# A change to a kernel

A Trainium2 kernel in raw Bass. Each change is traced through the code before it is run; then its result is given, and at the end why.

## The inputs

From the reference program:

~~~python
kernel_name = 'mk_gnn_preln_d4_gnn_r8_1c03f0'
~~~

The reference program's inputs, by name, type and shape:

~~~text
x: float32 [12500, 64]
src: int32 [200000]
dst: int32 [200000]
edge_attr_32: float32 [200000, 32]
edge_type_16: int32 [200000]
L0_gnn_weight: float32 [16, 64, 64]
L0_gnn_h_bias: float32 [64]
L0_gnn_loop_weight: float32 [64, 64]
L1_gnn_W: float32 [64, 128]
L1_gnn_b: float32 [64]
L2_gnn_W1: float32 [160, 128]
L2_gnn_b1: float32 [128]
L2_gnn_W2: float32 [128, 64]
L2_gnn_b2: float32 [64]
L2_gnn_Wn: float32 [64, 64]
L2_gnn_bn: float32 [64]
L3_gnn_u: float32 [256, 64]
L3_gnn_W1: float32 [96, 128]
L3_gnn_b1: float32 [128]
L3_gnn_W2: float32 [192, 64]
L3_gnn_b2: float32 [64]
~~~

## The kernel

This version passes the check below. Parts that the changes do not touch are left out, as marked.

~~~python
from contextlib import ExitStack
import concourse.bass as bass
from concourse import mybir
F32 = mybir.dt.float32
BF16 = mybir.dt.bfloat16
I32 = mybir.dt.int32
ALU = mybir.AluOpType
ACT = mybir.ActivationFunctionType
AX = mybir.AxisListType
DVE_ENGINE = mybir.EngineType.DVE
SP_ENGINE = mybir.EngineType.SP
ACT_ENGINE = mybir.EngineType.Activation
PE_ENGINE = mybir.EngineType.PE
P = 128
D = 64
FE = 32
H = 128
RELS = 16
DEG = D + FE
N = 12500
E = 200000
KW = 7
BLK = P * KW
NB = -(-N // BLK)
NPAD = NB * BLK
ACC_W = NPAD + P
PAIRS = NB // 2
TILES = 4
GE = P * TILES
PER = 8
SLOTS = 4
ITERS = -(-E // (GE * PER))
G = ITERS * PER
CH = -(-G // P)
PAD_DST = -1000000.0
MAX_PASSES = -(-N // P)
EPS = 1e-5
assert NB % 2 == 0 and GE == 512
def gnn_program(nc, x, src, dst, edge_attr, edge_type, w_rel, b_rel, w_loop, w_sum, b_sum,
                w1_mlp, b1_mlp, w2_mlp, b2_mlp, wn_mlp, bn_mlp, w1_lin, b1_lin, w2_lin, b2_lin, out):
    rel_table = nc.dram_tensor("rel_table", [NPAD * RELS, D], F32).ap()
    h1_table = nc.dram_tensor("h1_table", [NPAD, D], F32).ap()
    snd_table = nc.dram_tensor("snd_table", [NPAD, H], F32).ap()
    rcv_table = nc.dram_tensor("rcv_table", [ACC_W, H], F32).ap()
    h3_table = nc.dram_tensor("h3_table", [NPAD, D], F32).ap()
    with ExitStack() as ctx:
        def sb(name, shape, dt=F32, scope=ctx):
            return scope.enter_context(nc.sbuf_tensor(name, shape, dt))
        held = []
        def sem(name):
            held.append(nc.alloc_semaphore(name=name))
            return held[-1]
        def end_phase():
            nc.clear_and_free_semaphores(held)
            held.clear()
            nc.all_engine_barrier()
        xs = sb("xs", [P, NB, KW * D])
        acc = sb("acc", [P, ACC_W])
        rel_dst = sb("rel_dst", [P, (G + PER) * TILES])
        idx_src = sb("idx_src", [P, (G + PER) * TILES], I32)
        idx_rel = sb("idx_rel", [P, (G + PER) * TILES], I32)
# ... lines 62 to 66 left out
        ident = sb("ident", [P, P])
# ... lines 68 to 84 left out
        env = locals()
        env["own_weights"] = [None, wc1, wc2, wc3, None]
        env["sum_weights"] = [wp0, wp1, wp2, wp3a]
        env["tables"] = [rel_table, h1_table, (snd_table, rcv_table), h3_table, None]
        for layer in range(4):
            layer_phase(nc, sem, layer, env)
            if layer < 3:
                end_phase()
def setup(nc, sem, env):
    x, src, dst, edge_type = env["x"], env["src"], env["dst"], env["edge_type"]
    xs, ident, iota, ident_bf = env["xs"], env["ident"], env["iota"], env["ident_bf"]
    wc1, wc2, wc3, wp0, w0_parts = env["wc1"], env["wc2"], env["wc3"], env["wp0"], env["w0_parts"]
    schedule = env["schedule"]
    wp1, wp2, wp3a, wp3b = env["wp1"], env["wp2"], env["wp3a"], env["wp3b"]
    w_edge, acc, base_row, passes = env["w_edge"], env["acc"], env["base_row"], env["passes"]
    zeroed = sem("setup_zeroed")
    const_ready = sem("setup_const_ready")
    edges_loaded = sem("setup_edges_loaded")
    loaded = sem("setup_loaded")
    everything = sem("setup_everything")
    chain = sem("setup_chain")
    bad_ready = sem("setup_bad_ready")
    bad_summed = sem("setup_bad_summed")
    lists_ready = sem("setup_lists_ready")
    ready_made = sem("setup_ready_made")
    turned = sem("setup_turned")
    evacuated = sem("setup_evacuated")
    with ExitStack() as scope:
        def sb(name, shape, dt=F32):
            return scope.enter_context(nc.sbuf_tensor(name, shape, dt))
        raw_dst = sb("raw_dst", [P, CH, GE], I32)
        raw_src = sb("raw_src", [P, CH, GE], I32)
        raw_typ = sb("raw_typ", [P, CH, GE], I32)
        dst_f = sb("dst_f", [P, CH, GE])
        src_f = sb("src_f", [P, CH, GE])
        row_f = sb("row_f", [P, CH, GE])
        off_f = sb("off_f", [P, CH, GE])
        real = sb("real", [P, CH, GE])
        bad = sb("bad", [P, CH, GE])
        first = sb("first", [P, CH])
        base_f = sb("base_f", [P, CH])
        any_bad = sb("any_bad", [P, 1])
        fast = sb("fast", [P, 1])
        ones = sb("ones", [P, P])
        part = sb("part", [P, 1])
        w_sum_raw = sb("w_sum_raw", [D, 2 * D])
        w0 = sb("w0", [P, D + RELS * D])
        base_wide = sb("base_wide", [P, CH, NB])
        block_end = sb("block_end", [P, 1])
        iteration = sb("iteration", [NB, G])
        touched = sb("touched", [NB, G])
        ready = sb("ready", [NB, 1])
        turn_ps = [scope.enter_context(nc.psum_tensor(f"turn_ps{i}", [P, 512], F32)) for i in range(4)]
        row_ps = scope.enter_context(nc.psum_tensor("row_ps", [P, 512], F32))
        sum_ps = scope.enter_context(nc.psum_tensor("sum_ps", [P, 512], F32))
        w_ps = scope.enter_context(nc.psum_tensor("w_ps", [P, 512], F32))
        full_rows = E // (P * GE) * P * GE
        tail_rows = (E - full_rows) // GE
        tail_edges = E - full_rows - tail_rows * GE
        full_blocks = N // BLK
        tail_parts = (N - full_blocks * BLK) // KW
        tail_nodes = N - full_blocks * BLK - tail_parts * KW
        lists = [(env["rel_dst"], off_f), (env["idx_src"], src_f), (env["idx_rel"], row_f)]
        with nc.Block() as block:
            @block.gpsimd
            def _(pool):
                nc.gpsimd.memset(raw_dst[:, CH - 1, :], int(PAD_DST)).then_inc(zeroed, 1)
                nc.gpsimd.memset(raw_src[:, CH - 1, :], 0).then_inc(zeroed, 1)
                nc.gpsimd.memset(raw_typ[:, CH - 1, :], 0).then_inc(zeroed, 1)
                nc.gpsimd.memset(xs[:, NB - 1, :], 0.0).then_inc(zeroed, 1)
                nc.gpsimd.memset(w_edge[:, :], 0.0).then_inc(zeroed, 1)
                nc.gpsimd.memset(wc2[:, :], 0.0).then_inc(zeroed, 1)
                nc.gpsimd.memset(wp1[:, :], 0.0).then_inc(zeroed, 1)
                nc.gpsimd.iota(iota[:, :], [[1, P]], base=0, channel_multiplier=0,
                               allow_small_or_imprecise_dtypes=True).then_inc(const_ready, 1)
                nc.gpsimd.iota(part[:, :], [[0, 1]], base=0, channel_multiplier=1,
                               allow_small_or_imprecise_dtypes=True).then_inc(const_ready, 1)
                nc.gpsimd.iota(block_end[:, :], [[0, 1]], base=BLK, channel_multiplier=BLK,
                               allow_small_or_imprecise_dtypes=True).then_inc(const_ready, 1)
                nc.gpsimd.iota(iteration[:, :].rearrange("b (i g) -> b i g", g=PER), [[1, ITERS], [0, PER]],
                               base=1, channel_multiplier=0,
                               allow_small_or_imprecise_dtypes=True).then_inc(const_ready, 1)
                nc.gpsimd.memset(ones[:, :], 1.0).then_inc(const_ready, 1)
            @block.sync
            def _(sp):
                loads = []
                sp.wait_ge(zeroed, 7)
                for raw, edges in ((raw_dst, dst), (raw_src, src), (raw_typ, edge_type)):
                    loads.append((raw[:, 0:CH - 1, :],
                                  edges[0:full_rows].rearrange("(c g e) -> g c e", g=P, e=GE)))
                    loads.append((raw[0:tail_rows, CH - 1, :],
                                  edges[full_rows:full_rows + tail_rows * GE].rearrange("(g e) -> g e", e=GE)))
                    loads.append((raw[tail_rows:tail_rows + 1, CH - 1, 0:tail_edges],
                                  edges[E - tail_edges:E].rearrange("(a e) -> a e", a=1)))
                for to, of in loads:
                    sp.dma_start(to, of).then_inc(edges_loaded, 16)
                loads = []
                n0 = full_blocks * BLK
                loads.append((xs[:, 0:full_blocks, :],
                              x[0:n0, :].rearrange("(b p k) f -> p b (k f)", p=P, k=KW)))
                loads.append((xs[0:tail_parts, full_blocks, :],
                              x[n0:n0 + tail_parts * KW, :].rearrange("(p k) f -> p (k f)", k=KW)))
                loads.append((xs[tail_parts:tail_parts + 1, full_blocks, 0:tail_nodes * D],
                              x[N - tail_nodes:N, :].rearrange("(a k) f -> a (k f)", a=1)))
                bias = lambda b: b.rearrange("(a f) -> a f", a=1)
                for half in range(2):
                    rows = w0[half * D:(half + 1) * D, :]
                    loads.append((rows[:, 0:D], env["w_loop"]))
                    loads.append((rows[:, D:].rearrange("i (r o) -> i r o", r=RELS),
                                  env["w_rel"].rearrange("r i o -> i r o")))
                loads.append((wp0[D:D + 1, 0:D], bias(env["b_rel"])))
                loads.append((w_sum_raw[:, :], env["w_sum"]))
                loads.append((wc1[D:D + 1, :], bias(env["b_sum"])))
                loads.append((wc2[0:D, 0:D], env["wn_mlp"]))
                loads.append((wc2[0:D, D:D + H], env["w1_mlp"][0:D, :]))
                loads.append((wc2[0:D, D + H:], env["w1_mlp"][D:2 * D, :]))
                loads.append((wc2[D:D + 1, 0:D], bias(env["bn_mlp"])))
                loads.append((wc2[D:D + 1, D + H:], bias(env["b1_mlp"])))
                for u in range(TILES):
                    loads.append((w_edge[FE * u:FE * u + FE, H * u:H * u + H], env["w1_mlp"][2 * D:, :]))
                loads.append((wp2[:, :], env["w2_mlp"]))
                loads.append((wc2[DEG:DEG + 1, 0:D], bias(env["b2_mlp"])))
                loads.append((wc3[0:D, :], env["w2_lin"][0:D, :]))
                loads.append((wc3[D:D + 1, :], bias(env["b2_lin"])))
                loads.append((wp3a[0:D + FE, :], env["w1_lin"]))
                loads.append((wp3a[D + FE:D + FE + 1, :], bias(env["b1_lin"])))
                loads.append((wp3b[:, :], env["w2_lin"][D:, :]))
                for to, of in loads:
                    sp.dma_start(to, of).then_inc(loaded, 16)
                sp.wait_ge(loaded, 16 * len(loads))
                sp.sem_inc(everything, 1)
            @block.vector
            def _(dve):
                done = [0]
                def link(ins):
                    done[0] += 1
                    ins.then_inc(chain, 1)
                    dve.wait_ge(chain, done[0])
                dve.wait_ge(const_ready, 5)
                link(nc.vector.tensor_scalar(ident[:, :], iota[:, :], part[:, 0:1], None, ALU.is_equal))
                link(nc.vector.tensor_copy(ident_bf[:, :], ident[:, :]))
                dve.wait_ge(edges_loaded, 9 * 16)
                nc.vector.tensor_copy(src_f[:, :, :], raw_src[:, :, :])
                nc.vector.tensor_copy(dst_f[:, :, :], raw_dst[:, :, :])
                link(nc.vector.tensor_copy(row_f[:, :, :], raw_typ[:, :, :]))
                link(nc.vector.scalar_tensor_tensor(out=row_f[:, :, :], in0=src_f[:, :, :],
                                                    scalar=float(RELS), in1=row_f[:, :, :],
                                                    op0=ALU.mult, op1=ALU.add))
                link(nc.vector.tensor_scalar(base_f[:, :], dst_f[:, :, 0], 0.0, float(N - 1), ALU.is_lt,
                                             ALU.mult))
                link(nc.vector.scalar_tensor_tensor(out=first[:, :], in0=dst_f[:, :, 0], scalar=0.0,
                                                    in1=base_f[:, :], op0=ALU.max, op1=ALU.add))
                def spread(t):
                    return t[:, :].unsqueeze(2).to_broadcast([P, CH, GE])
                nc.vector.tensor_scalar(real[:, :, :], dst_f[:, :, :], 0.0, None, ALU.is_ge)
                link(nc.vector.tensor_tensor(off_f[:, :, :], dst_f[:, :, :], spread(first), ALU.subtract))
                link(nc.vector.scalar_tensor_tensor(out=real[:, :, :], in0=off_f[:, :, :], scalar=0.0,
                                                    in1=real[:, :, :], op0=ALU.is_lt, op1=ALU.mult))
                link(nc.vector.scalar_tensor_tensor(out=bad[:, :, :], in0=off_f[:, :, :], scalar=float(P),
                                                    in1=real[:, :, :], op0=ALU.is_ge, op1=ALU.add))
                nc.vector.tensor_reduce(any_bad[:, :], bad[:, :, :], AX.XY, ALU.max).then_inc(bad_ready, 1)
                dve.wait_ge(bad_summed, 1)
                link(nc.vector.tensor_scalar(fast[:, :], sum_ps[:, 0:1], 0.0, None, ALU.is_equal))
                nc.vector.tensor_scalar(passes[:, :], fast[0:1, :], float(1 - MAX_PASSES), float(MAX_PASSES),
                                        ALU.mult, ALU.add)
                link(nc.vector.tensor_scalar(base_f[:, :], first[:, :], fast[:, 0:1], None, ALU.mult))
                link(nc.vector.tensor_copy(base_wide[:, :, :],
                                           base_f[:, :].unsqueeze(2).to_broadcast([P, CH, NB])))
                nc.vector.tensor_tensor(off_f[:, :, :], dst_f[:, :, :], spread(base_f),
                                        ALU.subtract).then_inc(lists_ready, 1)
                dve.wait_ge(everything, 1)
                link(nc.vector.tensor_copy(w0_parts[:, 0, :], w0[:, :]))
                link(nc.vector.tensor_tensor(w0[:, :], w0[:, :], w0_parts[:, 0, :], ALU.subtract))
                link(nc.vector.tensor_copy(w0_parts[:, 1, :], w0[:, :]))
                nc.vector.tensor_tensor(w0_parts[0:D, 2, :], w0[0:D, :], w0_parts[0:D, 1, :], ALU.subtract)
                nc.vector.tensor_copy(w0_parts[D:P, 2, :], w0_parts[D:P, 0, :])
                nc.vector.tensor_copy(wp0[0:D, :], ident[0:D, 0:D])
                dve.wait_ge(turned, len(lists) * CH + 1)
                link(nc.vector.tensor_copy(base_row[:, :], row_ps[0:1, 0:CH * P]))
                nc.vector.memset(base_row[:, G:G + PER], P)
                link(nc.vector.scalar_tensor_tensor(out=touched[:, :], in0=row_ps[0:NB, 0:G],
                                                    scalar=block_end[0:NB, 0:1], in1=iteration[:, :],
                                                    op0=ALU.is_lt, op1=ALU.mult))
                nc.vector.tensor_reduce(ready[:, :], touched[:, :], AX.X, ALU.max).then_inc(ready_made, 1)
                dve.wait_ge(turned, len(lists) * CH + 3)
                nc.vector.tensor_copy(wc1[0:D, :], w_ps[0:D, 0:D])
                nc.vector.tensor_copy(wp1[0:D, 0:D], w_ps[0:D, D:2 * D])
                nc.vector.memset(wp1[DEG:DEG + 1, D:D + 1], 1.0)
                nc.vector.memset(schedule[:, 0:1], 0)
                dve.wait_ge(turned, len(lists) * CH + 4)
                nc.vector.tensor_copy(schedule[:, 1:NB + 1], sum_ps[0:1, 64:64 + NB])
            @block.tensor
            def _(pe):
                pe.wait_ge(bad_ready, 1)
                nc.tensor.matmul(sum_ps[:, 0:1], ones[:, :], any_bad[:, :], start=True,
                                 stop=True).then_inc(bad_summed, 1)
                pe.wait_ge(lists_ready, 1)
                for a, (_, laid) in enumerate(lists):
                    for c in range(CH):
                        n = a * CH + c
                        if n >= 4:
                            pe.wait_ge(evacuated, n - 3)
                        view = laid[:, c, :].rearrange("g (p u) -> g u p", u=TILES)
                        for u in range(TILES):
                            last = nc.tensor.transpose(turn_ps[n % 4][:, u * P:(u + 1) * P], view[:, u, :],
                                                       ident[:, :])
                        last.then_inc(turned, 1)
                for c in range(CH):
                    last = nc.tensor.matmul(row_ps[0:NB, c * P:(c + 1) * P], base_wide[:, c, :], ident[:, :],
                                            start=True, stop=True)
                last.then_inc(turned, 1)
                pe.wait_ge(everything, 1)
                for half in range(2):
                    nc.tensor.transpose(w_ps[0:D, half * D:(half + 1) * D],
                                        w_sum_raw[:, half * D:(half + 1) * D],
                                        ident[0:D, 0:D]).then_inc(turned, 1)
                pe.wait_ge(ready_made, 1)
                nc.tensor.matmul(sum_ps[0:1, 64:64 + NB], ready[:, :], ident[0:NB, 0:NB], start=True,
                                 stop=True).then_inc(turned, 1)
            @block.scalar
            def _(act):
                for n in range(len(lists) * CH):
                    to, c = lists[n // CH][0], n % CH
                    groups = min(P, G - c * P)
                    act.wait_ge(turned, n + 1)
                    turned_lists = turn_ps[n % 4][:, :].rearrange("p (u g) -> p u g", u=TILES)
                    if c == 0:
                        nc.scalar.activation(
                            to[:, G * TILES:(G + PER) * TILES].rearrange("p (g u) -> p u g", u=TILES),
                            turned_lists[:, :, 0:PER], ACT.Copy, bias=float(-P) if n == 0 else 0.0)
                    nc.scalar.copy(
                        to[:, c * GE:c * GE + groups * TILES].rearrange("p (g u) -> p u g", u=TILES),
                        turned_lists[:, :, 0:groups]).then_inc(evacuated, 1)
def first_nodes(nc, sem, xs, w0_parts, table, ident):
    step = sem("first_step")
    var_ready = sem("first_var_ready")
    std_ready = sem("first_std_ready")
    h_ready = sem("first_h_ready")
    turn_begun = sem("first_turn_begun")
    turned = sem("first_turned")
    high_ready = sem("first_high_ready")
    copy_begun = sem("first_copy_begun")
    high_copied = sem("first_high_copied")
    low_ready = sem("first_low_ready")
    own_ready = sem("first_own_ready")
    own_added = sem("first_own_added")
    rows_ready = sem("first_rows_ready")
    rows_copied = sem("first_rows_copied")
    stored = [sem(f"first_stored{k}") for k in range(KW)]
    STEPS = 11
    NORM_STEPS = 8
    with ExitStack() as scope:
        def sb(n, shape, dt=F32):
            return scope.enter_context(nc.sbuf_tensor("first_" + n, shape, dt))
        def ps(n, shape):
            return scope.enter_context(nc.psum_tensor("first_" + n, shape, F32))
# ... lines 341 to 347 left out
        rest = sb("rest", [P, BLK])
        rows = [sb(f"rows{k}", [P, RELS * D]) for k in range(KW)]
        own_ps = ps("own_ps", [P, 512])
        ht_ps = ps("ht_ps", [P, 1024])
        row_ps = [ps(f"row_ps{i}", [P, 1024]) for i in range(2)]
        with nc.Block() as block:
            @block.tensor
            def _(pe):
                pe.sem_inc(turned, 2)
                pe.sem_inc(own_ready, 1)
                pe.sem_inc(rows_ready, 2 * KW)
                def turn(b, s):
                    pe.wait_ge(h_ready, b + 1)
                    pe.wait_ge(low_ready, b + 1)
                    pe.sem_inc(turn_begun, 1)
                    for k in range(KW):
                        last = nc.tensor.transpose(ht_ps[0:D, k * P:(k + 1) * P], h[s][:, k, :], ident[:, :])
                    last.then_inc(turned, 1)
                def products(b, s, more):
                    def project(to, k, c0, c1):
                        nodes = slice(k * P, (k + 1) * P)
                        nc.tensor.matmul(to, ht_ab[s][:, nodes], w0_parts[:, 0, c0:c1], start=True,
                                         stop=False)
                        nc.tensor.matmul(to, ht_ab[s][:, nodes], w0_parts[:, 1, c0:c1], start=False,
                                         stop=False)
                        return nc.tensor.matmul(to, ht_ac[s][:, nodes], w0_parts[:, 2, c0:c1],
                                                start=False, stop=True)
                    pe.wait_ge(low_ready, b + 2)
                    pe.wait_ge(high_copied, b + 1)
                    pe.wait_ge(own_added, b + 1)
                    for k in range(KW):
                        last = project(own_ps[:, k * D:(k + 1) * D], k, 0, D)
                    last.then_inc(own_ready, 1)
                    for k in range(KW):
                        if k == 3 and more:
                            turn(b + 1, 1 - s)
                        slot = (s * KW + k) % 2
                        pe.wait_ge(rows_copied, b * KW + k + 1)
                        for c in range(0, RELS * D, 512):
                            last = project(row_ps[slot][:, c:c + 512], k, D + c, D + c + 512)
                        last.then_inc(rows_ready, 1)
                turn(0, 0)
                with pe.Fori(0, PAIRS - 1) as q:
                    for s in range(2):
                        products(q * 2 + s, s, True)
                products(NB - 2, 0, True)
                products(NB - 1, 1, False)
            @block.scalar
            def _(act):
                act.sem_inc(rows_copied, 2)
                def root(b):
                    act.wait_ge(var_ready, b + 1)
                    nc.scalar.activation(rstd[:, :], rstd[:, :], ACT.Sqrt).then_inc(std_ready, 1)
                def first_part(b, s):
                    act.wait_ge(rows_ready, (b + 1) * KW)
                    act.wait_ge(turned, b + 3)
                    nc.scalar.copy(ht_ab[s][0:D, :], ht_ps[0:D, 0:BLK]).then_inc(high_ready, 1)
                def copy_rows(b, s, more):
                    for k in range(KW):
                        if k == 1 and more:
                            root(b + 1)
                        if k == 3 and more:
                            first_part(b + 1, 1 - s)
                        slot = (s * KW + k) % 2
                        act.wait_ge(rows_ready, b * KW + k + 1 + 2 * KW)
                        act.wait_ge(stored[k], 16 * b + 16)
                        nc.scalar.copy(rows[k][:, :], row_ps[slot][:, :]).then_inc(rows_copied, 1)
                root(0)
                first_part(0, 0)
                with act.Fori(0, PAIRS - 1) as q:
                    for s in range(2):
                        copy_rows(q * 2 + s, s, True)
                copy_rows(NB - 2, 0, True)
                copy_rows(NB - 1, 1, False)
            @block.gpsimd
            def _(pool):
                with pool.Fori(0, PAIRS) as q:
                    for s in range(2):
                        b = q * 2 + s
                        pool.wait_ge(high_ready, b + 1)
                        pool.wait_ge(rows_ready, (b + 1) * KW)
                        pool.sem_inc(copy_begun, 1)
                        nc.gpsimd.tensor_copy(ht_ac[s][0:D, :], ht_ab[s][0:D, :]).then_inc(high_copied, 1)
            @block.vector
            def _(dve):
                dve.sem_inc(own_added, 1)
                dve.sem_inc(low_ready, 1)
                def linker(at):
                    done = [0]
                    def link(ins):
                        done[0] += 1
                        ins.then_inc(step, 1)
                        dve.wait_ge(step, at + done[0])
                    return link
                def normalise(b, s, at):
                    xb = xs[:, bass.ds(b, 1), :].rearrange("p a (k f) -> p (a k) f", k=KW)
                    link = linker(at)
                    norm_steps(nc, link, xb, mean[:, :], rstd[:, :], xc, sq)
                    dve.sem_inc(var_ready, 1)
                    dve.wait_ge(std_ready, b + 1)
                    link(nc.vector.reciprocal(rstd[:, :], rstd[:, :]))
                    dve.wait_ge(turned, b + 1)
                    link(nc.vector.scalar_tensor_tensor(
                        out=h[s][:, :, :], in0=xc[:, :, :], scalar=0.0,
                        in1=rstd[:, :].unsqueeze(2).to_broadcast([P, KW, D]), op0=ALU.max, op1=ALU.mult))
                    dve.sem_inc(h_ready, 1)
                def split(b, s, at):
                    link = linker(at)
                    dve.wait_ge(high_ready, b + 1)
                    dve.wait_ge(rows_ready, (b + 1) * KW)
                    link(nc.vector.tensor_tensor(rest[D:P, :], ht_ps[0:D, 0:BLK], ht_ab[s][0:D, :],
                                                 ALU.subtract))
                    link(nc.vector.tensor_copy(ht_ab[s][D:P, :], rest[D:P, :]))
                    link(nc.vector.tensor_tensor(ht_ac[s][D:P, :], rest[D:P, :], ht_ab[s][D:P, :],
                                                 ALU.subtract))
                    dve.sem_inc(low_ready, 1)
                def add_own(b):
                    xb = xs[:, bass.ds(b, 1), :].rearrange("p a f -> p (a f)")
                    dve.wait_ge(own_ready, b + 2)
                    nc.vector.tensor_tensor(xb, xb, own_ps[:, 0:KW * D], ALU.add).then_inc(own_added, 1)
                normalise(0, 0, 0)
                split(0, 0, NORM_STEPS)
                normalise(1, 1, STEPS)
                begin = STEPS + NORM_STEPS
                with dve.Fori(0, PAIRS - 1) as q:
                    for s in range(2):
                        b = q * 2 + s
                        split(b + 1, 1 - s, begin + b * STEPS)
                        add_own(b)
                        normalise(b + 2, s, begin + b * STEPS + STEPS - NORM_STEPS)
                split(NB - 1, 1, begin + (NB - 2) * STEPS)
                add_own(NB - 2)
                add_own(NB - 1)
            @block.sync
            def _(sp):
                to = table.rearrange("(b p k r) f -> b k p (r f)", p=P, k=KW, r=RELS)
                for k in range(KW):
                    sp.sem_inc(stored[k], 16)
                with sp.Fori(0, NB) as b:
                    for k in range(KW):
                        sp.wait_ge(rows_copied, b * KW + k + 3)
                        sp.dma_start(to[bass.ds(b, 1), k].rearrange("a p f -> (a p) f"),
                                     rows[k][:, :]).then_inc(stored[k], 16)
                for k in range(KW):
                    sp.wait_ge(stored[k], 16 * NB + 16)
def norm_steps(nc, link, xb, mean, var, xc, sq):
    link(nc.vector.tensor_reduce(mean, xb, AX.X, ALU.add))
    link(nc.vector.tensor_scalar(mean, mean, 1.0 / D, None, ALU.mult))
    link(nc.vector.tensor_tensor(xc[:, :, :], xb, mean.unsqueeze(2).to_broadcast([P, KW, D]), ALU.subtract))
    link(nc.vector.tensor_tensor(sq[:, :, :], xc[:, :, :], xc[:, :, :], ALU.mult))
    link(nc.vector.tensor_reduce(var, sq[:, :, :], AX.X, ALU.add))
    link(nc.vector.tensor_scalar(var, var, 1.0 / D, EPS, ALU.mult, ALU.add))
def layer_phase(nc, sem, layer, env):
# ... lines 501 to 509 left out
    ident, ident_bf, iota = env["ident"], env["ident_bf"], env["iota"]
    xs, rel_dst, edge_attr, out = env["xs"], env["rel_dst"], env["edge_attr"], env["out"]
    width = H if mlp else D
    sums = D + FE + 1 if layer == 0 else width
    idx_in = [sem(name + f"idx_in{g}") for g in range(PER)]
    gather_begun = sem(name + "gather_begun")
    branch_begun = sem(name + "branch_begun")
    gathered = [sem(name + f"gathered{g}") for g in range(PER)]
    sel_ready = sem(name + "sel_ready")
    summed = sem(name + "summed")
# ... lines 520 to 533 left out
    SLOT_PER, SLOT, DONE = 1, 1 + PER - SLOTS, 1 + PER
# ... lines 535 to 554 left out
    with ExitStack() as scope:
        def sb(n, shape, dt=F32):
            return scope.enter_context(nc.sbuf_tensor(name + n, shape, dt))
        def ps(n, shape=(P, 512), dt=F32):
            return scope.enter_context(nc.psum_tensor(name + n, list(shape), dt))
        idx_slot = [sb(f"idx{g}", [P, TILES], I32) for g in range(PER)]
        msg = [sb(f"msg{g}", [P, TILES, P if layer == 0 else width]) for g in range(PER)]
        sel = [sb(f"sel{j}", [P, TILES, P]) for j in range(SLOTS)]
        attr = [sb(f"attr{j}", [P, TILES * FE]) for j in range(SLOTS)] if layer in (0, 2) else None
        sum_ps = [ps(f"sum_ps{i}") for i in range(2)]
        window_iota = ps("window_iota")[:, 0:P]
        if mlp:
# ... lines 567 to 575 left out
        stage = sb("stage", [P, BLK])
        lin = sb("lin", [P, BLK]) if final else None
        mean = sb("mean", [P, KW])
        rstd = sb("rstd", [P, KW])
# ... lines 580 to 583 left out
        ht = sb("ht", [own_rows, BLK])
        rows = sb("rows", [P, 2, KW * H]) if nxt == 2 else None
        zero_rows = sb("zero_rows", [P, H]) if nxt == 2 else None
        post_ps = ps("post_ps")
        own_ps = (post_ps if mlp else ps("own_ps")) if not final else None
        ht_ps = ps("ht_ps") if not final else None
        row_ps = [ps(f"row_ps{i}") for i in range(2)] if nxt == 2 else None
        lin_ps = ps("lin_ps", (P, 1024)) if final else None
        out_w = D + 1 if nxt == 2 else D
        stores = 2 if nxt == 2 else 1
# ... lines 594 to 596 left out
        def load_passes(eng):
            return eng.value_load(env["passes"][0:1, 0:1], min_val=1, max_val=MAX_PASSES)
        def load_bases(engine_type, p, group, count=PER, highest=N - 1):
            _, values = nc.values_load_multi_w_load_instructions(
                env["base_row"][0:1, bass.ds(group, count)], engines=[engine_type], min_val=0, max_val=N - 1)
            return [nc.s_assert_within(v + p * P, min_val=0, max_val=highest,
                                       skip_runtime_bounds_check_because="the table is zero where p is not")
                    for v in values]
        def run(eng, engine_type, edges, nodes, each_pass=None):
            n_passes = load_passes(eng)
            with eng.Fori(0, n_passes) as p:
                with eng.Fori(0, NB) as b:
                    _, (lo, hi) = nc.values_load_multi_w_load_instructions(
                        env["schedule"][0:1, bass.ds(b, 2)], engines=[engine_type], min_val=0, max_val=ITERS)
                    with eng.If(lo < hi):
                        with eng.Fori(lo, hi) as i:
                            edges(p, nc.s_assert_within(
                                i, min_val=0, max_val=ITERS - 1,
                                skip_runtime_bounds_check_because="the schedule ends at ITERS"))
                    with eng.If(p == n_passes - 1):
                        nodes(b)
                if each_pass:
                    each_pass(p)
        with nc.Block() as block:
            @block.gpsimd
            def _(pool):
                of = table[0] if mlp else table
                with pool.Fori(0, load_passes(pool)) as p:
                    with pool.Fori(0, ITERS) as i:
                        n = p * ITERS + i
                        for g in range(PER):
                            pool.wait_ge(idx_in[g], n * 16 + 16)
                            pool.wait_ge(summed, n * PER + g + SLOT_PER)
                            pool.sem_inc(gather_begun, 1)
                            for u in range(TILES):
                                nc.gpsimd.indirect_dma_start(
                                    msg[g][:, u, 0:width], None, of,
                                    bass.IndirectOffsetOnAxis(ap=idx_slot[g][:, u:u + 1], axis=0),
                                ).then_inc(gathered[g], 16)
            @block.sync
            def _(sp):
                full = E // GE
                tail_parts = (E - full * GE) // TILES
                groups = edge_attr[0:full * GE, :].rearrange("(g p u) f -> g p (u f)", p=P, u=TILES)
                def load_idx(i, g):
                    sp.dma_start(idx_slot[g][:, :],
                                 idx[:, bass.ds((i * PER + g) * TILES, TILES)]).then_inc(idx_in[g], 16)
                def load_attr(n, i, g, base):
                    j = g % SLOTS
                    sp.wait_ge(flipped if mlp else attr_ready, n * PER + g + 1)
                    if (ITERS - 1) * PER + g < full:
                        at = nc.s_assert_within(i * PER + g, min_val=0, max_val=full - 1,
                                                skip_runtime_bounds_check_because="i is below ITERS")
                        sp.dma_start(attr[j][:, :],
                                     groups[bass.ds(at, 1)].rearrange("a p f -> (a p) f")
                                     ).then_inc(attr_in[g], 16)
                    else:
                        sp.sem_inc(branch_begun, 1)
                        with sp.If(i < ITERS - 1):
                            safe = nc.s_assert_within(
                                i * PER + g, min_val=0, max_val=full - 1,
                                skip_runtime_bounds_check_because="i is below the last iteration")
                            sp.dma_start(attr[j][:, :],
                                         groups[bass.ds(safe, 1)].rearrange("a p f -> (a p) f")
                                         ).then_inc(attr_in[g], 16)
                        with sp.Else():
                            if (ITERS - 1) * PER + g == full:
                                sp.dma_start(attr[j][0:tail_parts, :],
                                             edge_attr[full * GE:E, :].rearrange("(p u) f -> p (u f)",
                                                                                 u=TILES)
                                             ).then_inc(attr_in[g], 16)
                            else:
                                sp.dma_start(attr[j][:, :], groups[full - 1]).then_inc(attr_in[g], 16)
                    if mlp:
                        sp.wait_ge(pre_ready, n * PER + g + 1)
                        sp.dma_start(rcv[j][:, :],
                                     table[1][bass.ds(base, P), :]).then_inc(rcv_in[g], 16)
                for g in range(PER):
                    load_idx(0, g)
                if attr is not None:
                    bases = load_bases(SP_ENGINE, 0, 0, SLOTS) if mlp else [None] * SLOTS
                    for g in range(SLOTS):
                        load_attr(0, 0, g, bases[g])
                    sp.sem_inc(branch_begun, 1)
                with sp.Fori(0, load_passes(sp)) as p:
                    with sp.Fori(0, ITERS) as i:
                        n = p * ITERS + i
                        bases = load_bases(SP_ENGINE, p, i * PER + SLOTS, highest=NPAD) if mlp else [None] * PER
                        following = sp.snap((i + 1) % ITERS)
                        for g in range(PER):
                            sp.wait_ge(gathered[g], (n + 1) * TILES * 16)
                            load_idx(i + 1, g)
                            if attr is None:
                                continue
                            if g + SLOTS < PER:
# ... lines 692 to 696 left out
                for loaded in ahead:
                    sp.wait_ge(loaded, n_passes * (ITERS * 16) + 16)
                sp.sem_inc(branch_begun, 1)
            @block.scalar
            def _(act):
# ... lines 702 to 713 left out
                def place_attr(n, g):
                    j = g % SLOTS
                    act.wait_ge(attr_in[g], n * 16 + 16)
                    act.wait_ge(summed, n * PER + g + SLOT_PER)
                    nc.scalar.copy(msg[g][:, :, D:D + FE],
                                   attr[j][:, :].rearrange("p (u f) -> p u f", u=TILES)).then_inc(attr_ready, 1)
                def copy_flipped(n, g):
                    act.wait_ge(flipped, n * PER + g + 1 + SLOTS)
                    act.wait_ge(pre_ready, n * PER + g + 3)
                    nc.scalar.copy(attr_t[g % 2][:, :], attr_ps)
                    nc.scalar.copy(sel_t[g % 2][:, :], sel_ps).then_inc(flip_ready, 1)
                def widen(g):
                    j = g % SLOTS
                    nc.scalar.copy(sel[j][:, :, :], sel_bf[j][:, :, :])
                def relu(n, g):
                    act.wait_ge(pre_added, n * PER + g + DONE)
                    nc.scalar.activation(msg[g][:, :, :], msg[g][:, :, :], ACT.Relu).then_inc(relu_ready, 1)
                def edges(p, i):
                    n = p * ITERS + i
                    if layer == 0:
                        for g in range(PER):
                            place_attr(n, g)
                    if mlp:
                        for t in range(PER):
                            copy_flipped(n + (t + 2) // PER, (t + 2) % PER)
                            relu(n, t)
                            widen((t + 2) % PER)
                def nodes(b):
                    act.wait_ge(block_final, b + 1)
                    at = bass.ds(b * BLK, BLK)
                    nc.scalar.copy(stage[0:stage_rows, :], acc[0:stage_rows, at]).then_inc(staged, 1)
                    if final:
                        act.wait_ge(lin_ready, b + 1)
# ... lines 747 to 766 left out
                    for t, windows in enumerate(halves):
                        w0, cols = windows[0] * P, len(windows) * P
                        act.wait_ge(turned, b * 2 + t + 1)
                        nc.scalar.copy(ht[0:D, w0:w0 + cols], ht_ps[0:D, 0:cols]).then_inc(ht_ready, 1)
                    if nxt == 2:
                        act.wait_ge(stored, 16 * stores * (b + 1))
# ... lines 773 to 804 left out
            def _(dve):
# ... lines 806 to 821 left out
                def select(n, i, g):
                    j = g % SLOTS
                    dve.wait_ge(summed, n * PER + g + SLOT)
                    rel = rel_dst[:, bass.ds((i * PER + g) * TILES, TILES)]
                    to = sel_bf[j] if mlp else sel[j]
                    nc.vector.tensor_tensor(to[:, :, :], rel.unsqueeze(2).to_broadcast([P, TILES, P]),
                                            window_iota.unsqueeze(1).to_broadcast([P, TILES, P]),
                                            ALU.is_equal).then_inc(sel_ready, 1)
                def add_sender(n, g):
                    dve.wait_ge(pre_ready, n * PER + g + 1 + SLOTS)
                    dve.wait_ge(gathered[g], (n + 1) * TILES * 16)
                    rows_of = msg[g][:, :, :].rearrange("p u f -> p (u f)")
                    nc.vector.tensor_tensor(rows_of, pre_ps[g % 2][:, :], rows_of, ALU.add).then_inc(pre_added, 1)
                def add_sums(n, g, base):
                    dve.wait_ge(summed, n * PER + g + DONE)
                    dve.wait_ge(acc_added, n * PER + g + 2)
                    to = acc[0:sums, bass.ds(base, P)]
                    nc.vector.tensor_tensor(to, to, sum_ps[g % 2][0:sums, 0:P], ALU.add).then_inc(acc_added, 1)
                def edges(p, i):
                    n = p * ITERS + i
                    if mlp:
# ... lines 843 to 858 left out
                def nodes(b):
# ... lines 860 to 862 left out
                    def link(ins):
                        done[0] += 1
                        ins.then_inc(step, 1)
                        dve.wait_ge(step, b * steps + done[0])
# ... lines 867 to 893 left out
                    nc.vector.scalar_tensor_tensor(
                        out=h[:, :, :], in0=xc[:, :, :], scalar=0.0,
                        in1=rstd[:, :].unsqueeze(2).to_broadcast([P, KW, D]), op0=ALU.max,
                        op1=ALU.mult).then_inc(h_ready, 1)
                    dve.wait_ge(own_ready, b + 1)
                    link(nc.vector.tensor_tensor(xb, xb, own_ps[:, 0:KW * D].rearrange(
                        "p (k f) -> p k f", k=KW), ALU.add))
                    dve.sem_inc(own_added, 1)
                def next_window(p):
                    nc.vector.tensor_scalar(window_iota, window_iota, float(P), None,
                                            ALU.add).then_inc(shifted, 1)
                    dve.wait_ge(shifted, p + 2)
                if mlp:
# ... lines 907 to 910 left out
            def _(pe):
# ... lines 912 to 915 left out
                def flip(n, g):
                    j = g % SLOTS
                    pe.wait_ge(sel_ready, n * PER + g + 1)
                    pe.wait_ge(attr_in[g], n * 16 + 16)
                    pe.wait_ge(flip_ready, n * PER + g + 1)
                    for u in range(TILES):
                        nc.tensor.transpose(sel_ps[:, u * P:(u + 1) * P], sel_bf[j][:, u, :], ident_bf[:, :])
                    nc.tensor.transpose(attr_ps, attr[j][:, :], ident[:, :]).then_inc(flipped, 1)
                def hidden(n, g):
                    j = g % SLOTS
                    pe.wait_ge(flip_ready, n * PER + g + 2)
                    pe.wait_ge(rcv_in[g], n * 16 + 16)
                    pe.wait_ge(pre_added, n * PER + g + DONE - 2)
                    nc.tensor.matmul(pre_ps[g % 2][:, :], attr_t[g % 2][:, :], w_edge[:, :], start=True,
                                     stop=False)
                    for u in range(TILES):
                        last = nc.tensor.matmul(pre_ps[g % 2][:, u * H:(u + 1) * H],
                                                sel_t[g % 2][:, u * P:(u + 1) * P], rcv[j][:, :],
                                                start=False, stop=u == TILES - 1)
                    last.then_inc(pre_ready, 1)
                def sum_up(n, g):
# ... lines 937 to 940 left out
                    else:
                        pe.wait_ge(sel_ready, n * PER + g + 1)
                        pe.wait_ge(gathered[g], (n + 1) * TILES * 16)
                    if layer == 0:
                        pe.wait_ge(attr_ready, n * PER + g + 1 + SLOTS)
                    for u in range(TILES):
                        lhs = msg[g][:, u, 0:sums]
                        last = nc.tensor.matmul(sum_ps[g % 2][0:sums, 0:P], lhs, sel[j][:, u, :], start=u == 0,
                                                stop=u == TILES - 1)
                    last.then_inc(summed, 1)
                def edges(p, i):
                    n = p * ITERS + i
                    for t in range(PER):
                        if mlp:
                            flip(n + (t + 2) // PER, (t + 2) % PER)
                            hidden(n + (t + 1) // PER, (t + 1) % PER)
                        sum_up(n, t)
                def nodes(b):
# ... lines 959 to 991 left out
                    for k in range(KW):
                        pe.wait_ge(rows_copied, b * KW + k + (2 if k == 0 else 1))
                        nc.tensor.matmul(row_ps[k % 2][:, 0:2 * H],
                                         ht[:, k * P:(k + 1) * P], own_weights[:, D:D + 2 * H],
                                         start=True, stop=True).then_inc(rows_ready, 1)
                if mlp:
                    flip(0, 0)
# ... lines 999 to 1001 left out
_INS = ["x", "src", "dst", "edge_attr_32", "edge_type_16", "L0_gnn_weight", "L0_gnn_h_bias",
        "L0_gnn_loop_weight", "L1_gnn_W", "L1_gnn_b", "L2_gnn_W1", "L2_gnn_b1", "L2_gnn_W2", "L2_gnn_b2",
        "L2_gnn_Wn", "L2_gnn_bn", "L3_gnn_W1", "L3_gnn_b1", "L3_gnn_W2", "L3_gnn_b2"]
def kernel(**inputs):
# ... lines 1006 to 1011 left out
    for name in _INS:
        a = _np.ascontiguousarray(inputs[name])
        arrays[f"in_{name}_dram"] = a
        args.append(nc.dram_tensor(f"in_{name}_dram", a.shape, _mybir.dt.from_np(a.dtype),
                                   kind="ExternalInput").ap())
    out = nc.dram_tensor("out_0_dram", (N, D), _mybir.dt.float32, kind="ExternalOutput").ap()
# ... lines 1018 to 1021 left out
~~~

## The check

Each version is built for the chip and then run in the instruction-level simulator with its race detector on. The run must end, and the outputs must be finite and agree with the reference within bounds. A version can fail by a data race, a semaphore race, a deadlock, NaN or inf, wrong values, a read of memory that it has not written, or a refusal by the build. The simulator fills memory that was never written with NaN and refuses most reads of bytes that still belong to an earlier tile.

## Change 1, to the kernel above

~~~diff
--- before.py
+++ after.py
@@ -144,7 +144,7 @@
         full_blocks = N // BLK
         tail_parts = (N - full_blocks * BLK) // KW
         tail_nodes = N - full_blocks * BLK - tail_parts * KW
-        lists = [(env["rel_dst"], off_f), (env["idx_src"], src_f), (env["idx_rel"], row_f)]
+        lists = [(env["idx_src"], src_f), (env["idx_rel"], row_f), (env["rel_dst"], off_f)]
         with nc.Block() as block:
             @block.gpsimd
             def _(pool):
@@ -167,17 +167,20 @@
                 nc.gpsimd.memset(ones[:, :], 1.0).then_inc(const_ready, 1)
             @block.sync
             def _(sp):
-                loads = []
+                edge_lists = ((raw_dst, dst), (raw_src, src), (raw_typ, edge_type))
+                for raw, edges in edge_lists:
+                    sp.dma_start(raw[:, 0:CH - 1, :],
+                                 edges[0:full_rows].rearrange("(c g e) -> g c e", g=P, e=GE)
+                                 ).then_inc(edges_loaded, 16)
+                sp.wait_ge(zeroed, 3)
+                for raw, edges in edge_lists:
+                    sp.dma_start(raw[0:tail_rows, CH - 1, :],
+                                 edges[full_rows:full_rows + tail_rows * GE].rearrange("(g e) -> g e", e=GE)
+                                 ).then_inc(edges_loaded, 16)
+                    sp.dma_start(raw[tail_rows:tail_rows + 1, CH - 1, 0:tail_edges],
+                                 edges[E - tail_edges:E].rearrange("(a e) -> a e", a=1)
+                                 ).then_inc(edges_loaded, 16)
                 sp.wait_ge(zeroed, 7)
-                for raw, edges in ((raw_dst, dst), (raw_src, src), (raw_typ, edge_type)):
-                    loads.append((raw[:, 0:CH - 1, :],
-                                  edges[0:full_rows].rearrange("(c g e) -> g c e", g=P, e=GE)))
-                    loads.append((raw[0:tail_rows, CH - 1, :],
-                                  edges[full_rows:full_rows + tail_rows * GE].rearrange("(g e) -> g e", e=GE)))
-                    loads.append((raw[tail_rows:tail_rows + 1, CH - 1, 0:tail_edges],
-                                  edges[E - tail_edges:E].rearrange("(a e) -> a e", a=1)))
-                for to, of in loads:
-                    sp.dma_start(to, of).then_inc(edges_loaded, 16)
                 loads = []
                 n0 = full_blocks * BLK
                 loads.append((xs[:, 0:full_blocks, :],
@@ -224,12 +227,7 @@
                 link(nc.vector.tensor_scalar(ident[:, :], iota[:, :], part[:, 0:1], None, ALU.is_equal))
                 link(nc.vector.tensor_copy(ident_bf[:, :], ident[:, :]))
                 dve.wait_ge(edges_loaded, 9 * 16)
-                nc.vector.tensor_copy(src_f[:, :, :], raw_src[:, :, :])
-                nc.vector.tensor_copy(dst_f[:, :, :], raw_dst[:, :, :])
-                link(nc.vector.tensor_copy(row_f[:, :, :], raw_typ[:, :, :]))
-                link(nc.vector.scalar_tensor_tensor(out=row_f[:, :, :], in0=src_f[:, :, :],
-                                                    scalar=float(RELS), in1=row_f[:, :, :],
-                                                    op0=ALU.mult, op1=ALU.add))
+                link(nc.vector.tensor_copy(dst_f[:, :, :], raw_dst[:, :, :]))
                 link(nc.vector.tensor_scalar(base_f[:, :], dst_f[:, :, 0], 0.0, float(N - 1), ALU.is_lt,
                                              ALU.mult))
                 link(nc.vector.scalar_tensor_tensor(out=first[:, :], in0=dst_f[:, :, 0], scalar=0.0,
@@ -238,6 +236,10 @@
                     return t[:, :].unsqueeze(2).to_broadcast([P, CH, GE])
                 nc.vector.tensor_scalar(real[:, :, :], dst_f[:, :, :], 0.0, None, ALU.is_ge)
                 link(nc.vector.tensor_tensor(off_f[:, :, :], dst_f[:, :, :], spread(first), ALU.subtract))
+                dve.wait_ge(lists_ready, 2)
+                nc.vector.scalar_tensor_tensor(out=row_f[:, :, :], in0=src_f[:, :, :], scalar=float(RELS),
+                                               in1=row_f[:, :, :], op0=ALU.mult,
+                                               op1=ALU.add).then_inc(lists_ready, 1)
                 link(nc.vector.scalar_tensor_tensor(out=real[:, :, :], in0=off_f[:, :, :], scalar=0.0,
                                                     in1=real[:, :, :], op0=ALU.is_lt, op1=ALU.mult))
                 link(nc.vector.scalar_tensor_tensor(out=bad[:, :, :], in0=off_f[:, :, :], scalar=float(P),
@@ -275,11 +277,13 @@
                 nc.vector.tensor_copy(schedule[:, 1:NB + 1], sum_ps[0:1, 64:64 + NB])
             @block.tensor
             def _(pe):
-                pe.wait_ge(bad_ready, 1)
-                nc.tensor.matmul(sum_ps[:, 0:1], ones[:, :], any_bad[:, :], start=True,
-                                 stop=True).then_inc(bad_summed, 1)
-                pe.wait_ge(lists_ready, 1)
+                pe.wait_ge(chain, 1)
                 for a, (_, laid) in enumerate(lists):
+                    if a == 2:
+                        pe.wait_ge(bad_ready, 1)
+                        nc.tensor.matmul(sum_ps[:, 0:1], ones[:, :], any_bad[:, :], start=True,
+                                         stop=True).then_inc(bad_summed, 1)
+                    pe.wait_ge(lists_ready, (1, 3, 4)[a])
                     for c in range(CH):
                         n = a * CH + c
                         if n >= 4:
@@ -303,6 +307,9 @@
                                  stop=True).then_inc(turned, 1)
             @block.scalar
             def _(act):
+                act.wait_ge(edges_loaded, 9 * 16)
+                nc.scalar.copy(src_f[:, :, :], raw_src[:, :, :]).then_inc(lists_ready, 1)
+                nc.scalar.copy(row_f[:, :, :], raw_typ[:, :, :]).then_inc(lists_ready, 1)
                 for n in range(len(lists) * CH):
                     to, c = lists[n // CH][0], n % CH
                     groups = min(P, G - c * P)
@@ -311,7 +318,8 @@
                     if c == 0:
                         nc.scalar.activation(
                             to[:, G * TILES:(G + PER) * TILES].rearrange("p (g u) -> p u g", u=TILES),
-                            turned_lists[:, :, 0:PER], ACT.Copy, bias=float(-P) if n == 0 else 0.0)
+                            turned_lists[:, :, 0:PER], ACT.Copy,
+                            bias=float(-P) if to is env["rel_dst"] else 0.0)
                     nc.scalar.copy(
                         to[:, c * GE:c * GE + groups * TILES].rearrange("p (g u) -> p u g", u=TILES),
                         turned_lists[:, :, 0:groups]).then_inc(evacuated, 1)
@@ -621,18 +629,21 @@
             @block.gpsimd
             def _(pool):
                 of = table[0] if mlp else table
+                def gather(n, g, padding=False):
+                    pool.wait_ge(idx_in[g], n * 16 + 16)
+                    pool.wait_ge(summed, n * PER + g + SLOT_PER)
+                    pool.sem_inc(gather_begun, 1)
+                    for u in range(1 if padding else TILES):
+                        nc.gpsimd.indirect_dma_start(
+                            msg[g][:, u, 0:width], None, of,
+                            bass.IndirectOffsetOnAxis(ap=idx_slot[g][:, u:u + 1], axis=0),
+                        ).then_inc(gathered[g], 16 * TILES if padding else 16)
                 with pool.Fori(0, load_passes(pool)) as p:
-                    with pool.Fori(0, ITERS) as i:
-                        n = p * ITERS + i
+                    with pool.Fori(0, ITERS - 1) as i:
                         for g in range(PER):
-                            pool.wait_ge(idx_in[g], n * 16 + 16)
-                            pool.wait_ge(summed, n * PER + g + SLOT_PER)
-                            pool.sem_inc(gather_begun, 1)
-                            for u in range(TILES):
-                                nc.gpsimd.indirect_dma_start(
-                                    msg[g][:, u, 0:width], None, of,
-                                    bass.IndirectOffsetOnAxis(ap=idx_slot[g][:, u:u + 1], axis=0),
-                                ).then_inc(gathered[g], 16)
+                            gather(p * ITERS + i, g)
+                    for g in range(PER):
+                        gather(p * ITERS + (ITERS - 1), g, padding=(ITERS * PER - PER + g) * GE >= E)
             @block.sync
             def _(sp):
                 full = E // GE
~~~

### Trace

**Step 1. Hunks, in order.**
- `lists`: idx_src/src_f is now a=0, idx_rel/row_f a=1, rel_dst/off_f a=2.
- SP: nine edge DMAs reordered. Three bulk ones go first, six tails come after `zeroed` 3, then `zeroed` 7. Buffers raw_dst, raw_src, raw_typ; semaphore edges_loaded.
- DVE start: the src_f and row_f copies leave; the dst_f copy gets a chain link.
- DVE middle: wait lists_ready 2, then `row_f = src_f*16 + row_f` with a lists_ready increment.
- PE: wait chain 1; matmul into sum_ps moves to a=2; lists_ready waits 1, 3, 4.
- ACT: int32 to fp32 copies into src_f and row_f, each incrementing lists_ready.
- ACT: the -128 bias is chosen by `to is env["rel_dst"]`.
- Pool: gather loop runs 0..ITERS-1 exclusive, with the last trip peeled; a padding group does one DMA with a 64 increment on gathered[g].

**Step 2. Numbers.** GE*PER = 4096, so ITERS = ceil(200000/4096) = 49, G = 392, CH = 4. full_rows = 196608 = 3*65536, tail_rows = 3392//512 = 6, tail_edges = 320. NB = 14.

**Step 3. Edge loads before the memsets.** Could a bulk DMA overlap a memset? The bulk writes `raw[:, 0:CH - 1, :]`, chunks 0..2; Pool's memsets write `raw_dst[:, CH - 1, :]` and its two siblings, chunk 3. These are disjoint bytes. The tails write chunk 3, partitions 0..5 and partition 6 columns 0..319, after `sp.wait_ge(zeroed, 3)`.

Can `zeroed` 3 be met by the wrong increments? All seven come from Pool, and the first three in code order are the raw memsets. The Trainium skill's GPSIMD page says consecutive instructions do not synchronise its cores, but each core takes its share of N before N+1, and completion needs all eight cores. So memset 4 cannot complete before memset 3. The count of 3 names the right three. xs, w_edge, wc2 and wp1 loads still follow `zeroed` 7.

The DMA count is 3 + 3*2 = 9, so 144 on edges_loaded. DVE and ACT both wait for the full 144, no partial value.

**Step 4. ACT's new copies.** `nc.scalar.copy(src_f, raw_src)` follows the 144 wait; the tail memset reaches ACT through SP's wait and the tail DMAs. All 128x4x512 elements of raw_src are written: chunks 0..2 by DMA, chunk 3 by memset and tail. The same holds for raw_typ. Input is int32 in SBUF, output fp32 in SBUF, free size 2048. ScalarE computes in fp32 internally; src below 12500 and types below 16 are exact. The skill gives no rule against an int32 input there.

**Step 5. lists_ready.** Increments: ACT src_f (1), ACT row_f (2), DVE row_f (3), DVE off_f (4).
- DVE's own wait for 2 precedes both DVE increments, so only ACT's two can meet it.
- PE's wait for 1: the first increment is ACT src_f, since ACT is FIFO.
- PE's wait for 3: DVE row_f precedes off_f on DVE, and off_f sits behind `dve.wait_ge(bad_summed, 1)`, which PE posts only after passing 3. Only the intended increment can bring 3.
- PE's wait for 4: off_f alone.

No ambiguous wait exists.

**Step 6. DVE data order.** Link on dst_f covers base_f's read. `real` is unlinked and is followed by the linked off_f, then by the lists_ready wait and the row_f op, before real is read; the real read comes after a later instruction's chain completion. The row_f op reads both ACT outputs after count 2 and writes row_f in place; neighbours touch real and off_f, not row_f. PE at a=0 reads src_f while DVE reads src_f: two reads. PE reads row_f only after 3. off_f is overwritten for the last time before increment 4, and PE reads it only at a=2.

**Step 7. PE and the cycle question.** The transposes need ident: `pe.wait_ge(chain, 1)` is met by the first link, the ident write itself. `ones` at a=2 was made before const_ready 5, which DVE waits on before that link, so the order carries over. any_bad is behind bad_ready. base_wide was linked before off_f, hence before 4.

Can PE and DVE block each other? DVE needs ACT's two copies, which need only the loads. PE at a=0 fills n=0..3; at a=1, n=4 waits evacuated 1. ACT, after its copies, evacuates n=0 on turned 1. At n=7 PE waits evacuated 4. Then bad_ready comes from DVE, which needs nothing further from PE; PE posts bad_summed; DVE posts 4; n=8 waits evacuated 5, n=11 waits 8. No cycle. turned still totals 12 before the row_ps increment, so DVE's 13, 15 and 16 stand.

Banks: sum_ps, row_ps, w_ps and four turn_ps banks are separate. DVE reads sum_ps column 0 after bad_summed; PE's next write there waits ready_made, which is later on DVE.

**Step 8. Bias.** With a=2, c=0 is n=8; `to` is the same env object as the lists entry, so -128 goes to rel_dst's extra columns and 0 to the other two lists. Same values as before, in a new order.

**Step 9. Which groups are padding?** Condition (384+g)*512 >= 200000: g=6 gives 199680, false; g=7 gives 200192, true. Only group 391, wholly beyond E.

**Step 10. Counts.** gathered[7] at i=48 gains one 64 instead of 4*16; readers wait `(n + 1) * TILES * 16`, i.e. 49*64 = 3136 at n=48 with p=0, and 48*64 + 64 gives the same. Next pass, n=49 starts at 3136. idx_in, summed and gather_begun are touched once per group as before. For a 64 increment, the skill's DMA page says a completion increment that is a larger multiple of 16 has its excess added by Pool, so the full count still includes the data. Its overview says DMA semaphores increment by 16; the detailed page covers the larger multiple, so no refusal follows from the printed rules, though some doubt remains.

**Step 11. Does any reader meet unwritten msg bytes?** Slots u=1..3 of msg[7] are not refreshed at i=48. They hold trip 47's gather, which wrote all four (pass 0, i=0..47 precede). So the bytes are written and finite. In an MLP layer DVE adds pre_ps onto trip 47's relu output; finite too.

Is the order kept without the u=1..3 DMAs? DVE's `add_sender` waits gathered[7] = 3136, which includes the u=0 DMA issued after `pool.wait_ge(summed, n * PER + g + SLOT_PER)`. That wait orders it behind trip 47's matmul. sum_up's left-out MLP lines are not needed for this; its printed branch waits gathered[7].

**Step 12. Do stale values reach an output?** raw_dst there is -1000000. first = 0 + 12499 for that row, so rel_dst is -1000000 or -1012499. `window_iota` starts at the window columns and only grows by 128 per pass, at most about 12600. `is_equal` yields all zeros in sel[3], so stale finite rows contribute 0. The MLP sel_t is zero as well, leaving pre_ps finite.

**Step 13. Weighing.** The riskiest new access is the read of msg[7][:, 1:4] at trip 48; trip 47's gather wrote it and the zero sel rows cancel it. The next is the lists_ready chain shared by ACT and DVE, closed by `dve.wait_ge(lists_ready, 2)`. The remaining doubt is the 64 increment on one indirect DMA. No fault follows from the code; the forecast is a pass.

Verdict before the run: it passes the check (chance of passing: 84 in 100).

### Result

The version passed the check.

## Why change 1 passed

A near version failed with a data race:

~~~text
RaceCondition: Single-core race (core 0)
READ(ident) without proper synchronization with prior op WRITE(ident) which is DVE instruction #1, but this READ is only synchronized with DVE instructions through #0.
Prior Instruction I-108 : DVE TensorScalarPtr wait:S[setup_const_ready]>=5 out=[dt.float32@ident_set:[[128, 128], [1, 128]]] in=[dt.float32@iota_set:[[128, 128], [1, 128]], dt.float32@part_set:[[1, 128], [1, 1]]] op0=AluOpType.is_equal reverse0=False op1=AluOpType.bypass reverse1=False apply_transpose=False is_tensor_scalar_addr=False is_scalar_tensor_tensor=False is_tensor_tensor_scan=False negate_second_output=False  update:S[setup_chain]++1
[cut]
~~~

From that version to this one:

~~~diff
--- before.py
+++ after.py
@@ -278,4 +278,5 @@
             @block.tensor
             def _(pe):
+                pe.wait_ge(chain, 1)
                 for a, (_, laid) in enumerate(lists):
                     if a == 2:
~~~

The easiest break was the start of the tensor queue. Before the change its first instruction sat behind `pe.wait_ge(bad_ready, 1)`, which the Vector engine posts only after many links that follow the `ident` write, so every transpose had `ident` ordered for free. The change moves that wait into `if a == 2:`, and the transposes of `src_f` now begin much earlier. Their remaining wait, `pe.wait_ge(lists_ready, (1, 3, 4)[a])`, is met at a=0 by the scalar engine's copy of `src_f`, which waits only on `edges_loaded` and says nothing about `ident`.

The line that keeps it right is `pe.wait_ge(chain, 1)`: the first link is the `tensor_scalar` that writes `ident`, and the Vector engine waits on `chain` after each link, so the value 1 can only come from it.

The near version lacks just that line. Its message names a READ of `ident` not synchronised with the write I-108, whose `update:S[setup_chain]++1` is that increment. The reader is cut off; it is likely a transpose at a=0. The deciding rule, from the message and code: a read on another engine must be ordered after the write, for example by a wait that reaches the write's own increment or, as `bad_ready` did before the change, the increment of a later compute instruction on the writing engine.

The trace in hindsight. The forecast was right. Step 7 decided it: "met by the first link, the ident write itself". It closes the very pair that the near version's message names, though the last step ranked other accesses as riskiest. Recounted, G = 392, 144 on `edges_loaded`, padding only at g=7 and 3136 on `gathered[7]` hold. One detail of step 3 is false: `wp1` has no load, since the Vector engine fills it after `everything`, which SP posts after `zeroed` 7 and its loads, so the order still holds. Step 11 set aside left-out lines of `sum_up`. The result settles, for the build and simulator, the 64 increment on one indirect DMA and ACT's int32 input; for the chip both are not run."}

To carry over. When a change moves a wait later on one queue, list every operand that the wait had also ordered, constants such as an identity matrix included, and find the new wait that reaches each one's write.
